# A change to a kernel

A Trainium2 kernel in raw Bass. Each change is traced through the code before it is run; then its result is given, and at the end why.

## The inputs

From the reference program:

~~~python
kernel_name = 'mk_conv_attn_hybrid_d4_conv_nchw256_r2_570b21'
~~~

The reference program's inputs, by name, type and shape:

~~~text
x: float32 [4, 128, 32, 32]
L0_conv_Wq: float32 [128, 128]
L0_conv_Wk: float32 [128, 128]
L0_conv_Wv: float32 [128, 128]
L0_conv_bq: float32 [128]
L0_conv_bk: float32 [128]
L0_conv_bv: float32 [128]
L1_conv_dw_w: float32 [3, 128, 1, 3, 3]
L1_conv_dw_b: float32 [3, 128]
L1_conv_pw_w: float32 [3, 384, 128]
L1_conv_pw_b: float32 [3, 384]
L1_conv_pos_w: float32 [3, 128, 1, 3, 3]
L1_conv_pos_b: float32 [3, 128]
L1_conv_fusion_w: float32 [128, 384]
L1_conv_fusion_b: float32 [128]
L2_attn_WQ: float32 [128, 128]
L2_attn_WK: float32 [128, 128]
L2_attn_WV: float32 [128, 128]
L2_ffn_gate_w: float32 [128, 16]
L2_ffn_gate_b: float32 [16]
L2_ffn_w1: float32 [16, 128, 256]
L2_ffn_w2: float32 [16, 128, 256]
L2_ffn_w3: float32 [16, 256, 128]
L3_attn_edge_index: int32 [2, 32768]
L3_attn_edge_attr: float32 [32768, 3]
L3_attn_Wq: float32 [128, 128]
L3_attn_bq: float32 [128]
L3_attn_Wk: float32 [128, 128]
L3_attn_bk: float32 [128]
L3_attn_Wv: float32 [128, 128]
L3_attn_bv: float32 [128]
L3_attn_Wo: float32 [128, 128]
L3_attn_bo: float32 [128]
L3_attn_We: float32 [3, 8]
L3_attn_be: float32 [8]
L3_ffn_router_w: float32 [8, 128]
L3_ffn_w1: float32 [8, 128, 128]
L3_ffn_b1: float32 [8, 128]
L3_ffn_w2: float32 [8, 128, 128]
L3_ffn_b2: float32 [8, 128]
~~~

## The kernel

This version passes the check below. Parts that the changes do not touch are left out, as marked.

~~~python
import struct
from contextlib import ExitStack
import concourse.bass as bass
from concourse import mybir
F32 = mybir.dt.float32
BF16 = mybir.dt.bfloat16
U16 = mybir.dt.uint16
U32 = mybir.dt.uint32
I32 = mybir.dt.int32
ALU = mybir.AluOpType
ACT = mybir.ActivationFunctionType
AX = mybir.AxisListType
P = 128
B, C, H, W = 4, 128, 32, 32
N = H * W
TILES = B * N // P
HEADS, HD = 8, 16
# ... lines 18 to 31 left out
        for sem in self.sems:
# ... lines 33 to 35 left out
class Chain:
    def __init__(self, eng, sem, base=0):
        self.eng, self.sem, self.base, self.n = eng, sem, base, 0
    def __call__(self, ins):
        self.n += 1
        ins.then_inc(self.sem, 1)
        self.eng.wait_ge(self.sem, self.base + self.n)
# ... lines 43 to 47 left out
def at(t, i):
    if len(t.shape) == 3:
        return t[:, bass.ds(i, 1), :].rearrange("p o n -> p (o n)")
    return t[:, bass.ds(i, 1), :, :].rearrange("p o a n -> p (o a) n")
class Machine:
    def __init__(self, nc, ctx, ins):
        self.nc, self.ctx, self.ins = nc, ctx, ins
        self.xc = self.sb("x_channels", [P, B, N], F32)
        self.tt = self.xc[:].rearrange("p b (t c) -> p (b t) c", c=C)
        self.xnT = self.sb("normalised_channels", [P, B, N], F32)
        self.ident = self.sb("ident", [P, P], F32)
        self.identb = self.sb("identb", [P, P], BF16)
        self.sums_out, self.sums_in, self.inverse_out, self.inverse_in, self.gathered = (
            nc.alloc_semaphore(x) for x in ("sums_out", "sums_in", "inverse_out", "inverse_in", "gathered"))
# ... lines 62 to 64 left out
    def sb(self, name, shape, dt, ctx=None):
        return (ctx or self.ctx).enter_context(self.nc.sbuf_tensor(name, shape, dt))
    def psum(self, name, shape, ctx):
        return ctx.enter_context(self.nc.psum_tensor(f"{name}_bank", shape, F32))
    def sem(self, name, ctx):
        return ctx.semaphore(name)
# ... lines 71 to 73 left out
        zeroed, made, loaded = (m.sem(f"i_{x}", ctx) for x in ("zeroed", "made", "loaded"))
        block = ctx.enter_context(nc.Block())
        @block.sync
        def _(sp):
            sp.dma_start(m.xc[:], m.ins["x"].rearrange("b c h w -> c b (h w)")).then_inc(loaded, 16)
            sp.wait_ge(loaded, 16)
        @block.gpsimd
        def _(pool):
            pool.memset(m.ident[:], 0.0).then_inc(zeroed, 1)
            pool.memset(m.identb[:], 0.0).then_inc(zeroed, 1)
            pool.wait_ge(zeroed, 2)
            for one in (m.ident, m.identb):
                pool.affine_select(out=one[:], in_=one[:], compare_op=ALU.not_equal, fill=1.0, base=0,
                                   pattern=[[-1, P]], channel_multiplier=1).then_inc(made, 1)
            pool.wait_ge(made, 2)
def group_norm(m, name, out_of, eps=1e-5):
    nc = m.nc
    with Stage(nc) as ctx:
        sb = lambda n, s, dt=F32: m.sb(f"{name}_{n}", s, dt, ctx)
        group, stats, mv, moments = sb("group", [P, P]), sb("stats", [P, B * 2, 6]), sb("mv", [P, B, 2]), sb("moments", [P, 2, B])
        gm, rstd, tmp, epsb = sb("gm", [P, 2, B]), sb("rstd", [P, B]), sb("tmp", [P, B]), sb("eps", [P, 1])
        ps = m.psum(f"{name}_ps", [P, 2 * B], ctx)
        loaded, ready, summed, rooted, dve_step = (m.sem(f"{name}_{x}", ctx) for x in ("loaded", "ready", "summed", "rooted", "dve"))
        block = ctx.enter_context(nc.Block())
        @block.sync
        def _(sp):
            sp.dma_start(group[:], m.ins["c_group"]).then_inc(loaded, 16)
        @block.tensor
        def _(pe):
            pe.wait_ge(loaded, 16)
            pe.wait_ge(ready, 1)
            pe.matmul(ps[:], group[:], flat(moments[:]), start=True, stop=True).then_inc(summed, 1)
        @block.scalar
        def _(act):
            act.wait_ge(ready, 2)
            act.activation(tmp[:], rstd[:], ACT.Sqrt, bias=epsb[:]).then_inc(rooted, 1)
# ... lines 110 to 133 left out
def token_norm(m, name, keep=None, collected=None, beside=None, eps=1e-5):
    nc = m.nc
    G = 4
    GROUPS = TILES // G
    with Stage(nc) as ctx:
        sb = lambda n, s, dt=F32: m.sb(f"{name}_{n}", s, dt, ctx)
        xn = keep if keep is not None else sb("xn", [P, TILES, C])[:]
        stats, mv = sb("stats", [P, TILES, 6]), sb("mv", [P, TILES, 2])
        root, rstd, epsb = sb("root", [P, TILES]), sb("rstd", [P, TILES]), sb("eps", [P, 1])
        got = [sb(f"got{i}", [P, TILES, C]) for i in range(2)] if collected is not None else None
        ps = [m.psum(f"{name}_ps{i}", [P, G * P], ctx) for i in range(2)]
        beside_sync, beside_vector, beside_scalar, beside_tensor = beside(ctx) if beside else [None] * 4
        added, spread, ready, rooted, normed, turned, taken, dve_step = (
            m.sem(f"{name}_{x}", ctx) for x in ("added", "spread", "ready", "rooted", "normed", "turned", "taken", "dve"))
        block = ctx.enter_context(nc.Block())
        @block.sync
        def _(sp):
            if collected is not None:
                for g in range(GROUPS):
                    for i in range(2):
                        rows = collected.y[i * TILES * P:(i + 1) * TILES * P, :].rearrange("(p t) c -> p t c", t=TILES)
                        sp.dma_start(got[i][:, g * G:(g + 1) * G, :], rows[:, g * G:(g + 1) * G, :]).then_inc(m.fetched[g], 16)
            if beside:
                beside_sync(sp)
# ... lines 158 to 201 left out
        def _(pe):
            for g in range(GROUPS):
                if beside:
                    beside_tensor(pe, g)
                if g >= 2:
                    pe.wait_ge(taken, g - 1)
                pe.wait_ge(normed, G * (g + 1))
                for t in range(G):
                    last = pe.transpose(ps[g % 2][:, t * P:(t + 1) * P], xn[:, g * G + t, :], m.ident[:])
                last.then_inc(turned, 1)
def one_head_attention(m, name, wq, wk, wv, bq, bk, bv, scale, causal, routed=None, search=None):
    nc = m.nc
    T = N // P
    with Stage(nc) as ctx:
        sb = lambda n, s, dt=F32: m.sb(f"{name}_{n}", s, dt, ctx)
# ... lines 217 to 234 left out
        block = ctx.enter_context(nc.Block())
# ... lines 236 to 255 left out
            pool.tensor_copy(xs[:], m.xnT[:, 0, :]).then_inc(S["staged"], 1)
# ... lines 257 to 260 left out
                pool.tensor_copy(xs[:], m.xnT[:, b, :]).then_inc(S["staged"], 1)
# ... lines 262 to 269 left out
            def project(b, i):
                pe.wait_ge(S["staged"], b + 1)
                if not isinstance(b, int) or b > 0:
                    pe.wait_ge(S["exped"], b * T - 1 + i)
                    if causal:
                        pe.wait_ge(S["masked"], b * T - 1 + i)
                for h in range(2):
                    last = pe.matmul(s_ps[i][:, h * 512:(h + 1) * 512], w[:, i, :], xs[:, h * 512:(h + 1) * 512], start=True, stop=True)
                last.then_inc(S["qk_made"], 1)
# ... lines 279 to 385 left out
                dve.tensor_tensor(tile, r_ps[:, 0:P], tile, ALU.add).then_inc(S["added"], 1)
# ... lines 387 to 444 left out
def turn_activations(m, name, out=None):
    nc = m.nc
    G = 4
    with Stage(nc) as ctx:
        ps = [m.psum(f"{name}_ps{i}", [P, G * P], ctx) for i in range(4)]
        turned, taken, stored = (m.sem(f"{name}_{x}", ctx) for x in ("turned", "taken", "stored"))
        block = ctx.enter_context(nc.Block())
# ... lines 452 to 454 left out
        def _(pe):
            for g in range(GROUPS):
                if g >= 4:
                    pe.wait_ge(taken, g - 3)
                for t in range(G):
                    last = pe.transpose(ps[g % 4][:, t * P:(t + 1) * P], m.tt[:, g * G + t, :], m.ident[:])
                last.then_inc(turned, 1)
        @block.vector
        def _(dve):
            for g in range(GROUPS):
                dve.wait_ge(turned, g + 1)
                dve.tensor_copy(flat_x[:, g * G * P:(g + 1) * G * P], ps[g % 4][:]).then_inc(taken, 1)
        if out is not None:
            @block.sync
            def _(sp):
                for b in range(B):
                    sp.wait_ge(taken, (b + 1) * GROUPS // B)
                    sp.dma_start(out[b].rearrange("c h w -> c (h w)"), m.xc[:, b, :]).then_inc(stored, 16)
                sp.wait_ge(stored, B * 16)
# ... lines 474 to 481 left out
class HeadsFirst:
    def __init__(self, m, ctx, name, scratch, bias_parts=None):
# ... lines 484 to 486 left out
        self.cleared, self.biased = (m.nc.alloc_semaphore(f"{name}_{x}") for x in ("cleared", "biased"))
        self.qk_loaded, self.v_loaded = ([m.nc.alloc_semaphore(f"{name}_{x}_loaded{s}") for s in range(2)] for x in ("qk", "v"))
    def clear(self, pool):
        last = STACK + (6 if self.bias_parts is not None else 3)
# ... lines 491 to 511 left out
class HeadsEarly:
    def __init__(self, m, ctx, name, n, scratch):
# ... lines 514 to 516 left out
        self.cleared = m.nc.alloc_semaphore(f"{name}_cleared")
# ... lines 518 to 536 left out
def many_heads_attention(m, name, n, scratch, out, scale, bias_parts=None, ahead=None, early=None, first=None, later=()):
    nc = m.nc
    TN, CH = min(P, n), min(512, n)
    T, NH, NC = n // TN, n // CH, n // CH
# ... lines 541 to 548 left out
    G = R if whole else 1
# ... lines 550 to 556 left out
    SUMS = 4 * n // P
    with Stage(nc) as ctx:
        sb = lambda nm, s, dt=F32: m.sb(f"{name}_{nm}", s, dt, ctx)
# ... lines 560 to 569 left out
            spread, inverse, wide = sb("spread", [P, SUMS]), sb("inverse", [P, SUMS]), [sb(f"wide{i}", [P, n]) for i in range(2)]
# ... lines 571 to 577 left out
        scored, exped, mixed, kept, dve_step = (m.sem(f"{name}_{x}", ctx) for x in ("scored", "exped", "mixed", "kept", "dve"))
# ... lines 579 to 584 left out
        block = ctx.enter_context(nc.Block())
# ... lines 586 to 853 left out
        self.loaded = m.sem(f"scale{i}_loaded", ctx)
# ... lines 855 to 862 left out
def conv_head_inputs(m, name, sizes, scratch, padded, taps, ins, first):
# ... lines 864 to 866 left out
    FULL = N
    with Stage(nc) as ctx:
        sb = lambda nm, s, dt=F32: m.sb(f"{name}_{nm}", s, dt, ctx)
        weights = [ScaleWeights(m, ctx, i, ins) for i in range(3)]
        ROOM = max(FULL, B * (sizes[1] + 2) * sizes[1])
        src, pos = [sb(f"src{i}", [P, FULL]) for i in range(2)], [sb(f"pos{i}", [P, ROOM]) for i in range(2)]
# ... lines 873 to 882 left out
        block = ctx.enter_context(nc.Block())
        def size_of(r):
            i = ROUNDS[r][0]
            n = N if i < 2 else B * sizes[2] ** 2
            TN = min(P, sizes[i] ** 2)
# ... lines 888 to 905 left out
        def tokens(t, r, gaps=False):
# ... lines 907 to 934 left out
        def _(pool):
            for p in range(2):
                pool.memset(v[:, p, :].rearrange("p (t d) -> p t d", d=SLOT)[:, :, HD:SLOT], 1.0).then_inc(ones, 1)
            pool.wait_ge(ones, 2)
            first.clear(pool)
# ... lines 940 to 1015 left out
        def _(dve):
# ... lines 1017 to 1048 left out
            def pool_by_two(i):
                step = Chain(dve, pool_step, 2 * i)
                size, half, fine, coarse = sizes[i], sizes[i] // 2, padded[i], padded[i + 1]
# ... lines 1052 to 1086 left out
def head_inputs(m, name, scratch, first, wq, wk, wv, bq, bk, bv, k_scale):
    nc = m.nc
    n, T, CH = N, N // P, 512
    NC = n // CH
    with Stage(nc) as ctx:
        sb = lambda nm, s, dt=F32: m.sb(f"{name}_{nm}", s, dt, ctx)
        src = sb("src", [P, n])
# ... lines 1094 to 1098 left out
        ones, loaded, staged, qk_made, v_made, qk_kept, taken, cast, left, split, stored = (
            m.sem(f"{name}_{z}", ctx) for z in ("ones", "loaded", "staged", "qk_made", "v_made", "qk_kept", "taken", "cast", "left", "split", "stored"))
        block = ctx.enter_context(nc.Block())
# ... lines 1102 to 1127 left out
        def _(pool):
            for p in range(2):
                pool.memset(v[:, p, :].rearrange("p (t d) -> p t d", d=SLOT)[:, :, HD:SLOT], 1.0).then_inc(ones, 1)
            pool.wait_ge(ones, 2)
            first.clear(pool)
# ... lines 1133 to 1162 left out
        def _(dve):
            dve.sem_inc(taken, 1)
            dve.sem_inc(stored, 96)
            def split_batch(b, further):
# ... lines 1167 to 1172 left out
                bias = bvs[:].rearrange("p (o h d) -> p o h d", o=1, d=HD).broadcast_to((P, T, HEADS, HD))
# ... lines 1174 to 1183 left out
class Picks:
    def __init__(self, m, ctx, name, n_experts):
        self.one_hot = [m.sb(f"{name}_pick{i}", [P, TILES, n_experts], F32, ctx) for i in range(2)]
        self.weight = m.sb(f"{name}_weight", [P, TILES, 2], F32, ctx)
        self.slots = [m.sb(f"{name}_slots{i}", [P, TILES], U32, ctx) for i in range(2)]
def route(m, name, n_experts, gate, gate_bias, picks, combine=None, combineT=None):
    nc = m.nc
    E = n_experts
    with Stage(nc) as ctx:
        sb = lambda nm, s, dt=F32: m.sb(f"{name}_{nm}", s, dt, ctx)
        gw, gb, logits, iota = sb("gw", [P, E]), sb("gb", [P, E]), sb("logits", [P, TILES, E]), sb("iota", [P, E])
        top, index, indexf = sb("top", [P, TILES, 8]), sb("index", [P, TILES, 8], U32), sb("indexf", [P, TILES, 2])
        gap, odds, weight = sb("gap", [P, TILES]), sb("odds", [P, TILES]), picks.weight
        ps = m.psum(f"{name}_ps", [P, TILES, E], ctx)
        dT_ps = [m.psum(f"{name}_d{i}", [P, 512], ctx) for i in range(2)] if combineT is not None else None
        loaded, made, counted, compared, exped, combined, turned, taken, dve_step = (
            m.sem(f"{name}_{x}", ctx) for x in ("loaded", "made", "counted", "compared", "exped", "combined", "turned", "taken", "dve"))
        block = ctx.enter_context(nc.Block())
        n_loads = 2 if gate_bias is not None else 1
        @block.sync
        def _(sp):
            sp.dma_start(gw[:], gate).then_inc(loaded, 16)
            if gate_bias is not None:
                sp.dma_start(gb[:], gate_bias.rearrange("(o e) -> o e", o=1).broadcast_to((P, E))).then_inc(loaded, 16)
        @block.gpsimd
        def _(pool):
            pool.iota(iota[:], pattern=[[1, E]], base=0, channel_multiplier=0, allow_small_or_imprecise_dtypes=True).then_inc(counted, 1)
# ... lines 1211 to 1225 left out
        def _(act):
            act.wait_ge(compared, 1)
            act.activation(odds[:], gap[:], ACT.Exp).then_inc(exped, 1)
        @block.vector
        def _(dve):
# ... lines 1231 to 1249 left out
            numbers = iota[:].rearrange("p (o e) -> p o e", o=1).broadcast_to((P, TILES, E))
# ... lines 1251 to 1273 left out
def aim_spare(pool, zeros, zeroed, cleared, k):
# ... lines 1275 to 1279 left out
    pool.iota(zeros[:, :, C:C + 1], pattern=[[P, STEP_TILES]], base=SPARE + k * STEP_TILES * P, channel_multiplier=1,
              allow_small_or_imprecise_dtypes=True).then_inc(zeroed, 1)
# ... lines 1282 to 1287 left out
class EdgeSearch:
    CHUNK, KEYS = 2048, N // P
    def __init__(self, m, ctx, targets, attributes):
# ... lines 1291 to 1296 left out
        self.dram = m.nc.dram_tensor("edges_targets", [self.edges], U16, kind="Internal").ap()
    def place(self, ctx):
        m, E, K = self.m, self.edges, self.KEYS
        sb = lambda nm, s, dt=F32: m.sb(f"edges_{nm}", s, dt, ctx)
# ... lines 1301 to 1303 left out
        self.spot, self.miss, self.best, self.index = sb("spot", [P, self.chunks, K]), sb("miss", [P, self.chunks, K]), sb("best", [P, K]), sb("index", [P, K], U32)
        self.loaded, self.packed, self.sent, self.keyed, self.keys_set, self.searched, self.indexed, self.ones, self.dve_step = (
            m.sem(f"edges_{x}", ctx) for x in ("loaded", "packed", "sent", "keyed", "keys_set", "searched", "indexed", "ones", "dve"))
# ... lines 1307 to 1330 left out
        step = Chain(dve, self.dve_step)
# ... lines 1332 to 1350 left out
    def choose(self, dve):
        step = Chain(dve, self.dve_step, self.steps)
# ... lines 1353 to 1362 left out
def edge_bias(m, name, ctx, search, we, be, bias_parts):
    K = EdgeSearch.KEYS
    sb = lambda nm, s, dt=F32: m.sb(f"{name}_{nm}", s, dt, ctx)
    rows, rowsT, wb = search.rows, sb("rowsT", [4, N]), sb("wb", [4, HEADS])
    bias, rest, parts = sb("bias", [HEADS, N]), sb("rest", [HEADS, N]), sb("parts", [HEADS, 3, N], BF16)
    ps, b_ps = m.psum(f"{name}_ps", [P, N], ctx), m.psum(f"{name}_b", [P, N], ctx)
    weighted, masked, turned, kept, summed, biased, cast, left, split, stored = (
# ... lines 1370 to 1421 left out
def attend_and_route(m, name, wq, wk, wv, scale, routed, weights, gate, gate_bias):
    nc = m.nc
    T, E = N // P, 16
    with Stage(nc) as ctx:
        sb = lambda n, s, dt=F32: m.sb(f"{name}_{n}", s, dt, ctx)
# ... lines 1427 to 1431 left out
        stats, mv = sb("stats", [P, TILES, 6]), sb("mv", [P, TILES, 2])
        root, rstd, shift, epsb = sb("root", [P, T]), sb("rstd", [P, T]), sb("shift", [P, T]), sb("eps", [P, 1])
        xT = sb("xT", [P, N])
        gw, gb, logits = sb("gw", [P, E]), sb("gb", [P, E]), sb("logits", [P, T, E])
        top, index, indexf = sb("top", [P, T, 8]), sb("index", [P, T, 8], U32), sb("indexf", [P, T, 2])
        gap, odds, weight = sb("gap", [P, T]), sb("odds", [P, T]), sb("weight", [P, T, 2])
        numbers, segment, sixteen = sb("numbers", [P, E]), sb("segment", [P, E, T]), sb("sixteen", [P, E])
        one_hot, both = [sb(f"one_hot{i}", [P, E, T]) for i in range(2)], sb("both", [P, E, T])
        after, ones = sb("after", [P, P]), sb("ones", [P, P])
        filled, place, older = sb("filled", [P, E, T]), sb("place", [P, E, T]), sb("older", [P, E, T])
        count, room, last_shift, base = [sb(f"count{i}", [P, E]) for i in range(2)], [sb(f"room{i}", [P, E]) for i in range(2)], sb("last_shift", [P, E]), sb("base", [P, 1])
# ... lines 1443 to 1449 left out
        x_ps = m.psum(f"{name}_x", [P, 512], ctx)
        logits_ps, total_ps, within_ps = (x_ps[:, i * P:(i + 1) * P] for i in range(3))
        loaded, projected, proj_kept, scored, maxed, exped, masked, turned, turn_kept, mixed, added, dve_step = (
            m.sem(f"{name}_{x}", ctx) for x in ("loaded", "projected", "proj_kept", "scored", "maxed", "exped", "masked", "turned",
                                                "turn_kept", "mixed", "added", "dve"))
        spread, measured, rooted, shifted, normed, doubled, x_turned, x_taken, logits_made, compared, odds_made, weighed, armed, picked, counted, placed = (
            m.sem(f"{name}_{x}", ctx) for x in ("spread", "measured", "rooted", "shifted", "normed", "doubled", "x_turned", "x_taken", "logits_made",
                                                "compared", "odds_made", "weighed", "armed", "picked", "counted", "placed"))
# ... lines 1458 to 1503 left out
        def _(pe):
            def project(b, c):
# ... lines 1506 to 1527 left out
            def turn(g):
                b, t = divmod(g, T)
                pe.wait_ge(masked, g + 1)
                if g >= 1:
                    pe.wait_ge(turn_kept, g)
                if t == 4 or g == 0:
                    pe.wait_ge(proj_kept, 6 * min(b + 2, B) if g else 6)
                for j in range(t + 1):
                    last = pe.transpose(t_ps[:, j, :], prob[g % 2][:, j * P:(j + 1) * P], m.ident[:])
                last.then_inc(turned, 1)
# ... lines 1538 to 1594 left out
        def _(act):
# ... lines 1596 to 1614 left out
            def take_root(f):
                act.wait_ge(measured, (f + 1) * T)
                if f >= 1:
                    act.wait_ge(shifted, f)
                act.activation(root[:], mv[:, f * T:(f + 1) * T, 1], ACT.Sqrt, bias=epsb[:]).then_inc(rooted, 1)
            def normalise(f, first, end):
                act.wait_ge(shifted, f + 1)
                for t in range(first, end):
                    act.activation(rows[:, f * T + t, 0, 0:C], m.tt[:, f * T + t, :], ACT.Identity, bias=shift[:, t:t + 1], scale=rstd[:, t:t + 1]).then_inc(normed, 1)
# ... lines 1624 to 1631 left out
            def take_odds(f):
                act.wait_ge(compared, f + 1)
                act.activation(odds[:], gap[:], ACT.Exp).then_inc(odds_made, 1)
# ... lines 1635 to 1680 left out
        def _(dve):
# ... lines 1682 to 1703 left out
            def measure(g):
                dve.wait_ge(added, g + 1)
                dve.bn_stats(stats[:, g, :], m.tt[:, g, :]).then_inc(spread, 1)
                dve.wait_ge(spread, g + 1)
                dve.bn_aggr(mv[:, g, :], stats[:, g, :]).then_inc(measured, 1)
            def find_shift(f):
                dve.wait_ge(rooted, f + 1)
                dve.wait_ge(measured, (f + 1) * T)
                if f >= 1:
                    dve.wait_ge(normed, f * T)
                then(dve.reciprocal(rstd[:], root[:]))
                dve.scalar_tensor_tensor(out=shift[:], in0=mv[:, f * T:(f + 1) * T, 0], scalar=-1.0, in1=rstd[:], op0=ALU.mult, op1=ALU.mult).then_inc(shifted, 1)
            def choose(f):
# ... lines 1717 to 1807 left out
def routed_experts(m, name, n_experts, weights, routed):
# ... lines 1809 to 1812 left out
    with Stage(nc) as ctx:
# ... lines 1814 to 1816 left out
        xT, gate, hidT, w_now = pairs("xT", [P, P]), pairs("gate", [P, HC, P]), pairs("hidT", [P, HC, P]), pairs("w_now", [P, 2 * hidden])
        x_ps, h_ps, y_ps = ([m.psum(f"{name}_{x}{i}", [P, 512], ctx) for i in range(2)] for x in ("xp", "hp", "yp"))
        x_in, y_out = [m.sem(f"{name}_x_in{q}", ctx) for q in range(CHUNKS)], m.y_out
        x_turned, x_kept, opened, gated, made, mixed, y_kept, aimed, w_kept = (
# ... lines 1821 to 1824 left out
        def _(sp):
            for q in range(CHUNKS):
                sp.dma_start(xs[:, q * CHUNK:(q + 1) * CHUNK, :], x_tiles[:, q * CHUNK:(q + 1) * CHUNK, :]).then_inc(x_in[q], 16)
            for i in range(1, STEPS):
                for q in range(CHUNKS):
                    sp.wait_ge(y_kept, 2 + (i - 1) * ST + (q + 1) * CHUNK)
                    sp.dma_start(xs[:, q * CHUNK:(q + 1) * CHUNK, :], x_tiles[:, i * ST + q * CHUNK:i * ST + (q + 1) * CHUNK, :]).then_inc(x_in[q], 16)
        @block.gpsimd
        def _(pool):
            for i in range(STEPS):
                for j in range(ST):
                    pool.wait_ge(y_kept, 3 + i * ST + j)
                    pool.indirect_dma_start(out=routed.y, out_offset=bass.IndirectOffsetOnAxis(ap=aims[:, j:j + 1], axis=0),
                                            in_=ys[:, j, :], in_offset=None).then_inc(y_out[j // CHUNK], 16)
            for q in range(CHUNKS):
                pool.wait_ge(y_out[q], 16 * CHUNK * STEPS)
# ... lines 1841 to 1874 left out
        def _(act):
            act.sem_inc(x_kept, 2)
            for i in range(STEPS):
# ... lines 1878 to 1881 left out
                def open_gate(j):
                    act.wait_ge(opened, i * ST + j + 3)
                    act.wait_ge(made, i * ST + j + 1)
                    act.activation(gate[j % 2][:].rearrange("p k t -> p (k t)"), h_ps[j % 2][:, 0:hidden], ACT.Silu).then_inc(gated, 1)
                def keep_weights(j):
                    expert = act.value_load(routed.tile_expert[0:1, i * ST + j:i * ST + j + 1], min_val=0, max_val=E - 1)
                    act.wait_ge(opened, i * ST + j + 1)
                    act.activation(w_now[j % 2][:], w12[:, bass.ds(expert, 1), :].rearrange("p o h -> p (o h)"), ACT.Copy).then_inc(w_kept, 1)
# ... lines 1890 to 1896 left out
        def _(dve):
            dve.sem_inc(made, 2)
            dve.sem_inc(y_kept, 2)
            for i in range(STEPS):
                def make(j):
                    dve.wait_ge(gated, i * ST + j + 1)
                    dve.wait_ge(mixed, i * ST + j + 1)
                    dve.tensor_tensor(hidT[j % 2][:].rearrange("p k t -> p (k t)"), gate[j % 2][:].rearrange("p k t -> p (k t)"), h_ps[j % 2][:, hidden:2 * hidden], ALU.mult).then_inc(made, 1)
                def keep_y(j):
# ... lines 1906 to 1913 left out
                    dve.tensor_scalar(ys[:, j, :], y_ps[j % 2][:, 0:C], xs[:, j, C + 1:C + 2], None, ALU.mult).then_inc(y_kept, 1)
# ... lines 1915 to 1919 left out
def gelu_experts(m, name, n_experts, w1, b1, w2, b2, combine, combineT, xn):
    nc = m.nc
    E, TG = n_experts, 4
    GROUPS = TILES // TG
    with Stage(nc) as ctx:
# ... lines 1925 to 1930 left out
        loaded, staged, opened, made, mixed, biased, bias_added, added = (
            m.sem(f"{name}_{x}", ctx) for x in ("loaded", "staged", "opened", "made", "mixed", "biased", "bias_added", "added"))
        block = ctx.enter_context(nc.Block())
        @block.sync
        def _(sp):
            sp.dma_start(w1s[:], w1.rearrange("e c h -> c e h")).then_inc(loaded, 16)
            sp.dma_start(w2s[:], w2.rearrange("e h c -> h e c")).then_inc(loaded, 16)
            sp.dma_start(b1s[:], b1).then_inc(loaded, 16)
            sp.dma_start(b2s[:], b2).then_inc(loaded, 16)
        @block.tensor
        def _(pe):
            pe.wait_ge(loaded, 64)
            with pe.Fori(0, GROUPS) as g:
                x = m.xnT[:].rearrange("p b n -> p (b n)")[:, bass.ds(g * 512, 512)]
                pe.wait_ge(staged, g + 1)
# ... lines 1946 to 1948 left out
                last.then_inc(biased, 1)
                def closing(e):
                    pe.wait_ge(made, g * E + e + 1)
                    pe.wait_ge(added, 2 + g * E + e - 1)
# ... lines 1953 to 1955 left out
                for e in range(E):
                    if e >= 2:
                        pe.wait_ge(made, g * E + e - 1)
# ... lines 1959 to 1963 left out
        def _(act):
            act.wait_ge(loaded, 64)
            with act.Fori(0, GROUPS) as g:
                for e in range(E):
                    act.wait_ge(opened, g * E + e + 1)
                    if e >= 2:
                        act.wait_ge(mixed, g * E + e - 1)
                    act.activation(hid[e % 2][:], h_ps[e % 2][:], ACT.Gelu, bias=b1s[:, e:e + 1]).then_inc(made, 1)
        @block.vector
        def _(dve):
            dve.sem_inc(added, 2)
            dve.sem_inc(bias_added, 2)
            def stage_share(g):
                dve.tensor_copy(share[:], combineT[:, bass.ds(g, 1), :].rearrange("p o n -> p (o n)")).then_inc(staged, 1)
            def add_group(g, further):
                group = m.tt[:, bass.ds(g * TG, TG), :]
                dve.wait_ge(biased, g + 1)
                dve.tensor_tensor(group, group, b_ps[:].rearrange("p (t c) -> p t c", c=C), ALU.add).then_inc(bias_added, 1)
                dve.wait_ge(bias_added, 2 * g + 3)
                dve.tensor_tensor(group, group, xn[:, bass.ds(g * TG, TG), :], ALU.add).then_inc(bias_added, 1)
# ... lines 1984 to 1986 left out
                for e in range(E):
                    dve.wait_ge(mixed, g * E + e + 1)
                    dve.wait_ge(added, 2 + g * E + e)
                    for t in range(TG):
                        tile = m.tt[:, bass.ds(g * TG + t, 1), :].rearrange("p o c -> p (o c)")
                        weight = combine[:, bass.ds(g * TG + t, 1), e:e + 1].rearrange("p o e -> p (o e)")
                        last = dve.scalar_tensor_tensor(out=tile, in0=o_ps[e % 2][:, t * P:(t + 1) * P], scalar=weight, in1=tile, op0=ALU.mult, op1=ALU.add)
                    last.then_inc(added, 1)
            stage_share(0)
            with dve.Fori(0, GROUPS - 1) as g:
                add_group(g, True)
            add_group(GROUPS - 1, False)
class Ahead:
    def __init__(self, plain, padded):
        self.plain, self.padded = plain, padded
        self.loads = len(plain) + 8 * len(padded)
    def clear(self, pool, zeroed):
        for to, _ in self.padded:
            pool.memset(to[:], 0.0).then_inc(zeroed, 1)
    def load(self, sp, zeroed, loaded):
        for to, dram in self.plain:
            sp.dma_start(to, dram).then_inc(loaded, 16)
        sp.wait_ge(zeroed, len(self.padded))
        for to, rows in self.padded:
            for half in range(2):
                for j in range(4):
# ... lines 2013 to 2059 stand in the diff
    first_row, last_row = (rows * t - 1) // factor, (rows * t + rows) // factor
    return range(max(0, first_row) * side // P, min(last, last_row * side) // P + 1)
def fuse_and_norm(m, name, outs, wp, up2, up4, fbb, eps=1e-5):
    nc = m.nc
    T = N // P
    with Stage(nc) as ctx:
        sb = lambda nm, s, dt=F32: m.sb(f"{name}_{nm}", s, dt, ctx)
        f = [sb(f"f{i}", [P, 3, C]) for i in range(2)]
        xn, stats, mv = [sb(f"xn{i}", [P, T, C]) for i in range(2)], sb("stats", [P, TILES, 6]), sb("mv", [P, TILES, 2])
        root, rstd, epsb = sb("root", [P, TILES]), sb("rstd", [P, TILES]), sb("eps", [P, 1])
        f_ps = m.psum(f"{name}_f", [P, 4, C], ctx)
        ps = [m.psum(f"{name}_ps{i}", [P, T, C], ctx) for i in range(2)]
        x_ps = [m.psum(f"{name}_x{i}", [P, 512], ctx) for i in range(2)]
        projected, kept, fused, added, spread, measured, rooted, normed, turned, taken, dve_step = (
            m.sem(f"{name}_{x}", ctx) for x in ("projected", "kept_", "fused", "added", "spread", "measured", "rooted", "normed", "turned", "taken", "dve"))
        block = ctx.enter_context(nc.Block())
        @block.tensor
        def _(pe):
            def project(b):
                if b >= 1:
                    pe.wait_ge(kept, 2 * b)
                for k in range(2):
                    for half in range(2):
                        pe.matmul(f_ps[:, k, :], outs[1][:, half, b, k * P:(k + 1) * P], wp[1][:, half, :], start=(half == 0), stop=(half == 1))
                for half in range(2):
                    last = pe.matmul(f_ps[0:64, 2, :], outs[2][:, half, b, :], wp[2][:, half, :], start=(half == 0), stop=(half == 1))
                last.then_inc(projected, 1)
            def fuse(b):
                if b >= 2:
                    pe.wait_ge(added, b - 1)
                for t in range(T):
                    cols = slice(t * P, (t + 1) * P)
                    pe.matmul(ps[b % 2][:, t, :], m.xc[:, b, cols], m.ident[:], start=True, stop=False)
# ... lines 2093 to 2100 left out
            def turn(b):
                for h in range(2):
                    if b >= 1:
                        pe.wait_ge(taken, 2 * b + h - 1)
                    pe.wait_ge(normed, b * T + 4 * h + 4)
                    for t in range(4):
                        last = pe.transpose(x_ps[h][:, t * P:(t + 1) * P], xn[b % 2][:, 4 * h + t, :], m.ident[:])
                    last.then_inc(turned, 1)
# ... lines 2109 to 2117 left out
        def _(act):
            def take(b):
                for h in range(2):
                    act.wait_ge(turned, 2 * b + h + 1)
                    act.activation(m.xnT[:, b, h * 512:(h + 1) * 512], x_ps[h][:], ACT.Copy).then_inc(taken, 1)
            for b in range(B):
                act.wait_ge(measured, b + 1)
                act.activation(root[:, b * T:(b + 1) * T], mv[:, b * T:(b + 1) * T, 1], ACT.Sqrt, bias=epsb[:]).then_inc(rooted, 1)
# ... lines 2126 to 2129 left out
        def _(dve):
            step = Chain(dve, dve_step)
            step(dve.memset(epsb[:], eps))
            def keep(b):
# ... lines 2134 to 2138 left out
            def add(b):
                dve.wait_ge(fused, b + 1)
                dve.tensor_tensor(m.tt[:, b * T:(b + 1) * T, :], ps[b % 2][:], fbb[:].rearrange("p (o c) -> p o c", o=1).broadcast_to((P, T, C)), ALU.add).then_inc(added, 1)
            def measure(b):
                dve.wait_ge(added, b + 1)
                for t in range(b * T, (b + 1) * T):
                    dve.bn_stats(stats[:, t, :], m.tt[:, t, :]).then_inc(spread, 1)
                dve.wait_ge(spread, (b + 1) * T)
                for t in range(b * T, (b + 1) * T):
                    last = dve.bn_aggr(mv[:, t, :], stats[:, t, :])
                last.then_inc(measured, 1)
            def normalise(b):
                tiles = slice(b * T, (b + 1) * T)
                dve.wait_ge(measured, b + 1)
                dve.wait_ge(rooted, b + 1)
                if b >= 2:
                    dve.wait_ge(turned, 2 * b - 2)
                step(dve.reciprocal(rstd[:, tiles], root[:, tiles]))
                for t in range(T):
                    g = b * T + t
                    dve.tensor_scalar(xn[b % 2][:, t, :], m.tt[:, g, :], mv[:, g, 0:1], rstd[:, g:g + 1], ALU.subtract, ALU.mult).then_inc(normed, 1)
# ... lines 2160 to 2166 left out
def scaled_attention_block(m, ins):
    nc = m.nc
    sizes = (H, H // 2, H // 4)
    with ExitStack() as outer:
        scratch = [HeadScratch(nc, f"scale{i}", s * s) for i, s in enumerate(sizes)]
        first = HeadsFirst(m, outer, "scale0", scratch[0])
        with Stage(nc) as ctx:
# ... lines 2174 to 2177 left out
            with nc.Block() as block:
                @block.sync
                def _(sp):
                    for i in range(3):
                        for j, kind in enumerate(("dw", "pos")):
                            sp.dma_start(taps[i][:, j, 0:9], ins[f"L1_conv_{kind}_w"][i].rearrange("c o y x -> c (o y x)")).then_inc(tap_loaded, 16)
                            sp.dma_start(taps[i][:, j, 9:10], ins[f"L1_conv_{kind}_b"][i].rearrange("(c o) -> c o", o=1)).then_inc(tap_loaded, 16)
                    sp.wait_ge(tap_loaded, 12 * 16)
                @block.gpsimd
                def _(pool):
                    for one in padded:
                        pool.memset(one[:], 0.0).then_inc(bordered, 1)
                    pool.wait_ge(bordered, 3)
# ... lines 2191 to 2194 left out
        early = [None] + [HeadsEarly(m, outer, f"scale{i}", sizes[i] ** 2, scratch[i]) for i in (1, 2)]
        for i, s in enumerate(sizes):
            if i == 2:
                wp = [m.sb(f"fuse_w{i}", [P, 2, C], F32, outer) for i in range(3)]
                up2, up4, fb = m.sb("up2", [P, 2, N], F32, outer), m.sb("up4", [64, N], F32, outer), m.sb("fb", [P, C], F32, outer)
                fusion_w = ins["L1_conv_fusion_w"]
                ahead = Ahead([(up2[:], ins["c_up2"].rearrange("(k p) n -> p k n", p=P)), (up4[:], ins["c_up4"]),
                               (fb[:], ins["L1_conv_fusion_b"].rearrange("(o c) -> o c", o=1).broadcast_to((P, C)))],
                              [(wp[j], fusion_w[j * C:(j + 1) * C, :]) for j in range(3)])
            many_heads_attention(m, f"heads{i}", s * s, scratch[i], outs[i], HD ** -0.5, ahead=ahead if i == 2 else None,
                                 early=early[i], first=first if i == 0 else None, later=early[1:] if i == 0 else ())
        fuse_and_norm(m, "fuse", outs, wp, up2, up4, fb)
def hybrid_kernel(nc, ins, out):
    with ExitStack() as ctx:
        m = Machine(nc, ctx, ins)
        make_identities(m)
        search = EdgeSearch(m, ctx, ins["targets"], ins["attributes"])
        routed = Routed(m, ctx)
        group_norm(m, "gn0", lambda b: (m.xc[:, b, :], m.xnT[:, b, :]))
        one_head_attention(m, "attn0", *(ins[f"L0_conv_{x}"] for x in ("Wq", "Wk", "Wv", "bq", "bk", "bv")), 1.0, False, routed=routed, search=search)
        scaled_attention_block(m, ins)
        with ExitStack() as layer:
            weights = ExpertWeights(m, layer, 16, 2 * C, ins["L2_ffn_w1"], ins["L2_ffn_w2"], ins["L2_ffn_w3"])
            attend_and_route(m, "attn2", ins["L2_attn_WQ"], ins["L2_attn_WK"], ins["L2_attn_WV"], C ** -0.5, routed, weights, ins["L2_ffn_gate_w"], ins["L2_ffn_gate_b"])
            routed_experts(m, "experts2", 16, weights, routed)
        bias_parts = nc.dram_tensor("bias_parts", [3, HEADS, N], BF16, kind="Internal").ap()
        beside = lambda ctx: edge_bias(m, "edges", ctx, search, ins["L3_attn_We"], ins["L3_attn_be"], bias_parts)
        token_norm(m, "ln4", collected=routed, beside=beside)
        with ExitStack() as layer:
            heads_out = m.sb("heads_out", [P, 2, B, N], F32, layer)
            scratch = HeadScratch(nc, "edge", N)
            first = HeadsFirst(m, layer, "edge", scratch, bias_parts)
            head_inputs(m, "in3", scratch, first, *(ins[f"L3_attn_{x}"] for x in ("Wq", "Wk", "Wv", "bq", "bk", "bv")), k_scale=HD ** -0.5)
# ... lines 2228 to 2239 stand in the diff
    import numpy as np
    def line(fine):
        at_ = (np.arange(fine) + 0.5) / factor - 0.5
        weight = np.maximum(0.0, 1.0 - np.abs(at_[None, :] - np.arange(fine // factor)[:, None]))
        return weight / weight.sum(0, keepdims=True)
    return np.kron(line(H), line(W)).astype(np.float32)
def kernel(**inputs):
    import numpy as np
    from concourse import bacc
    from concourse.bass_utils import run_bass_kernel_spmd
    arrays = {name: np.asarray(a) for name, a in inputs.items()}
    for name in ("L0_conv_Wq", "L0_conv_Wk", "L0_conv_Wv", "L2_attn_WQ", "L2_attn_WK", "L2_attn_WV", "L1_conv_fusion_w", "L3_ffn_router_w", "L3_ffn_b1"):
        arrays[name] = arrays[name].T
    arrays["L1_conv_pw_w"] = arrays["L1_conv_pw_w"].transpose(0, 2, 1)
    arrays["targets"] = arrays.pop("L3_attn_edge_index")[1, ::-1]
    arrays["attributes"] = arrays.pop("L3_attn_edge_attr")[::-1]
    arrays["c_group"] = np.kron(np.eye(C // 4), np.full((4, 4), 0.25)).astype(np.float32)
    arrays["c_after"] = -np.tril(np.ones((P, P), np.float32))
    arrays["c_tril"] = np.tril(np.ones((P, P), np.float32))
    arrays["c_up2"], arrays["c_up4"] = spreading_matrix(2), spreading_matrix(4)
    nc = bacc.Bacc("TRN2", target_bir_lowering=False, num_devices=1)
    ins = {}
    for name in arrays:
        arrays[name] = np.ascontiguousarray(arrays[name])
        ins[name] = nc.dram_tensor(name, arrays[name].shape, mybir.dt.from_np(arrays[name].dtype), kind="ExternalInput").ap()
    out = nc.dram_tensor("out", (B, C, H, W), F32, kind="ExternalOutput").ap()
    hybrid_kernel(nc, ins, out)
    return run_bass_kernel_spmd(nc, [arrays], core_ids=[0]).results[0]["out"]
~~~

## The check

Each version is built for the chip and then run in the instruction-level simulator with its race detector on. The run must end, and the outputs must be finite and agree with the reference within bounds. A version can fail by a data race, a semaphore race, a deadlock, NaN or inf, wrong values, a read of memory that it has not written, or a refusal by the build. The simulator fills memory that was never written with NaN and refuses most reads of bytes that still belong to an earlier tile.

## Change 1, to the kernel above

~~~diff
--- before.py
+++ after.py
@@ -2013,47 +2013,164 @@
                     first = half * 64 + j * HD
                     sp.dma_start(to[j * SLOT:j * SLOT + HD, half, :], rows[first:first + HD, :]).then_inc(loaded, 16)
         sp.wait_ge(loaded, self.loads * 16)
-def output_projection(m, name, heads_out, wp, bob):
+def project_and_route(m, name, heads_out, wp, bob, n_experts, gate, combine, combineT, xn, eps=1e-5):
     nc = m.nc
-    T = N // P
+    T, E = N // P, n_experts
     with Stage(nc) as ctx:
         sb = lambda nm, s, dt=F32: m.sb(f"{name}_{nm}", s, dt, ctx)
-        src, total = [sb(f"src{i}", [P, 2, N]) for i in range(2)], [sb(f"total{i}", [P, T, C]) for i in range(2)]
+        stats, mv = sb("stats", [P, TILES, 6]), sb("mv", [P, TILES, 2])
+        root, rstd, shift, epsb = sb("root", [P, TILES]), sb("rstd", [P, TILES]), sb("shift", [P, TILES]), sb("eps", [P, 1])
+        gw, iota, logits = sb("gw", [P, E]), sb("iota", [P, E]), sb("logits", [P, T, E])
+        top, index, indexf = sb("top", [P, T, 8]), sb("index", [P, T, 8], U32), sb("indexf", [P, T, 2])
+        gap, odds, weight, one_hot = sb("gap", [P, T]), sb("odds", [P, T]), sb("weight", [P, T, 2]), [sb(f"one_hot{i}", [P, T, E]) for i in range(2)]
         ps = [m.psum(f"{name}_ps{i}", [P, T, C], ctx) for i in range(2)]
-        staged, made, taken, added = (m.sem(f"{name}_{x}", ctx) for x in ("staged", "made", "taken", "added"))
+        x_ps = m.psum(f"{name}_x", [P, 2, 512], ctx)
+        logits_ps, d_ps = m.psum(f"{name}_l", [P, T, E], ctx), m.psum(f"{name}_d", [P, 512], ctx)
+        loaded, counted, biased, made, added, spread, measured, rooted, shifted, normed, turned, taken = (
+            m.sem(f"{name}_{x}", ctx) for x in ("loaded", "counted", "biased", "made", "added", "spread", "measured", "rooted", "shifted", "normed", "turned", "taken"))
+        judged, compared, exped, combined, d_turned, d_taken, dve_step = (
+            m.sem(f"{name}_{x}", ctx) for x in ("judged", "compared", "exped", "combined", "d_turned", "d_taken", "dve"))
         block = ctx.enter_context(nc.Block())
+        numbers = iota[:].rearrange("p (o e) -> p o e", o=1).broadcast_to((P, T, E))
+        @block.sync
+        def _(sp):
+            sp.dma_start(gw[:], gate).then_inc(loaded, 16)
+        @block.gpsimd
+        def _(pool):
+            for b in range(B):
+                tiles = m.tt[:, b * T:(b + 1) * T, :]
+                pool.tensor_tensor(tiles, tiles, bob[:].rearrange("p (o c) -> p o c", o=1).broadcast_to((P, T, C)), ALU.add).then_inc(biased, 1)
+            pool.iota(iota[:], pattern=[[1, E]], base=0, channel_multiplier=0, allow_small_or_imprecise_dtypes=True).then_inc(counted, 1)
+        @block.tensor
+        def _(pe):
+            def project(b):
+                if b >= 2:
+                    pe.wait_ge(added, b - 1)
+                for t in range(T):
+                    for half in range(2):
+                        last = pe.matmul(ps[b % 2][:, t, :], heads_out[:, half, b, t * P:(t + 1) * P], wp[:, half, :], start=(half == 0), stop=(half == 1))
+                last.then_inc(made, 1)
+            def turn(b):
+                for h in range(2):
+                    if b >= 1:
+                        pe.wait_ge(taken, 2 * b + h - 1)
+                    pe.wait_ge(normed, b * T + 4 * h + 4)
+                    for t in range(4):
+                        last = pe.transpose(x_ps[:, h, t * P:(t + 1) * P], xn[:, b * T + 4 * h + t, :], m.ident[:])
+                    last.then_inc(turned, 1)
+            def judge(b):
+                pe.wait_ge(loaded, 16)
+                pe.wait_ge(taken, 2 * b + 2)
+                if b >= 1:
+                    pe.wait_ge(compared, b)
+                for t in range(T):
+                    last = pe.matmul(logits_ps[:, t, :], m.xnT[:, b, t * P:(t + 1) * P], gw[:], start=True, stop=True)
+                last.then_inc(judged, 1)
+            def turn_weights(b):
+                pe.wait_ge(combined, b + 1)
+                for h in range(2):
+                    if b or h:
+                        pe.wait_ge(d_taken, 2 * b + h)
+                    for t in range(4):
+                        last = pe.transpose(d_ps[0:E, t * P:(t + 1) * P], combine[:, b * T + 4 * h + t, :], m.ident[:])
+                    last.then_inc(d_turned, 1)
+            project(0)
+            project(1)
+            for b in range(B):
+                turn(b)
+                if b + 2 < B:
+                    project(b + 2)
+                judge(b)
+                if b >= 1:
+                    turn_weights(b - 1)
+            turn_weights(B - 1)
         @block.scalar
         def _(act):
-            act.sem_inc(made, 2)
-            with act.Fori(0, B // 2) as i:
-                for p in range(2):
-                    b = 2 * i + p
-                    act.wait_ge(made, b + 1)
-                    act.activation(src[p][:], heads_out[:, :, bass.ds(b, 1), :].rearrange("p h o n -> p (h o) n"), ACT.Copy).then_inc(staged, 1)
-        @block.tensor
-        def _(pe):
-            with pe.Fori(0, B // 2) as i:
-                for p in range(2):
-                    b = 2 * i + p
-                    pe.wait_ge(staged, b + 1)
-                    pe.wait_ge(taken, b + 1)
-                    for t in range(T):
-                        for half in range(2):
-                            last = pe.matmul(ps[p][:, t, :], src[p][:, half, t * P:(t + 1) * P], wp[:, half, :], start=(half == 0), stop=(half == 1))
-                    last.then_inc(made, 1)
+            def take_root(b):
+                act.wait_ge(measured, b + 1)
+                act.activation(root[:, b * T:(b + 1) * T], mv[:, b * T:(b + 1) * T, 1], ACT.Sqrt, bias=epsb[:]).then_inc(rooted, 1)
+            def normalise(b):
+                act.wait_ge(shifted, b + 1)
+                for g in range(b * T, (b + 1) * T):
+                    act.activation(xn[:, g, :], m.tt[:, g, :], ACT.Identity, bias=shift[:, g:g + 1], scale=rstd[:, g:g + 1]).then_inc(normed, 1)
+            def take(b):
+                for h in range(2):
+                    act.wait_ge(turned, 2 * b + h + 1)
+                    act.activation(m.xnT[:, b, h * 512:(h + 1) * 512], x_ps[:, h, :], ACT.Copy).then_inc(taken, 1)
+            def take_odds(b):
+                act.wait_ge(compared, b + 1)
+                act.activation(odds[:], gap[:], ACT.Exp).then_inc(exped, 1)
+            for b in range(B):
+                take_root(b)
+                normalise(b)
+                take(b)
+                if b >= 1:
+                    take_odds(b - 1)
+            take_odds(B - 1)
         @block.vector
         def _(dve):
-            dve.sem_inc(taken, 2)
-            dve.sem_inc(added, 2)
-            with dve.Fori(0, B // 2) as i:
-                for p in range(2):
-                    b = 2 * i + p
-                    dve.wait_ge(made, b + 3)
-                    dve.wait_ge(added, b + 1)
-                    dve.tensor_tensor(total[p][:], ps[p][:], bob[:].rearrange("p (o c) -> p o c", o=1).broadcast_to((P, T, C)), ALU.add).then_inc(taken, 1)
-                    dve.wait_ge(taken, b + 3)
-                    tokens = at(m.xc, b)
-                    dve.tensor_tensor(tokens, tokens, total[p][:].rearrange("p t c -> p (t c)"), ALU.add).then_inc(added, 1)
+            step = Chain(dve, dve_step)
+            step(dve.memset(epsb[:], eps))
+            def measure(b):
+                tiles = slice(b * T, (b + 1) * T)
+                dve.wait_ge(made, b + 1)
+                dve.wait_ge(biased, b + 1)
+                dve.tensor_tensor(m.tt[:, tiles, :], m.tt[:, tiles, :], ps[b % 2][:], ALU.add).then_inc(added, 1)
+                dve.wait_ge(added, b + 1)
+                for t in range(b * T, (b + 1) * T):
+                    dve.bn_stats(stats[:, t, :], m.tt[:, t, :]).then_inc(spread, 1)
+                dve.wait_ge(spread, (b + 1) * T)
+                for t in range(b * T, (b + 1) * T):
+                    last = dve.bn_aggr(mv[:, t, :], stats[:, t, :])
+                last.then_inc(measured, 1)
+            def find_shift(b):
+                tiles = slice(b * T, (b + 1) * T)
+                dve.wait_ge(rooted, b + 1)
+                dve.wait_ge(measured, b + 1)
+                step(dve.reciprocal(rstd[:, tiles], root[:, tiles]))
+                dve.scalar_tensor_tensor(out=shift[:, tiles], in0=mv[:, tiles, 0], scalar=-1.0, in1=rstd[:, tiles], op0=ALU.mult, op1=ALU.mult).then_inc(shifted, 1)
+            def choose(b):
+                dve.wait_ge(judged, b + 1)
+                step(dve.tensor_copy(logits[:], logits_ps[:]))
+                for t in range(T):
+                    last = dve.max(top[:, t, :], logits[:, t, :])
+                step(last)
+                if b >= 1:
+                    dve.wait_ge(exped, b)
+                dve.tensor_tensor(gap[:], top[:, :, 1], top[:, :, 0], ALU.subtract).then_inc(compared, 1)
+                for t in range(T):
+                    last = dve.max_index(index[:, t, :], top[:, t, :], logits[:, t, :])
+                step(last)
+                step(dve.tensor_copy(indexf[:], index[:, :, 0:2]))
+                dve.wait_ge(counted, 1)
+                for i in range(2):
+                    last = dve.tensor_tensor(one_hot[i][:], numbers, indexf[:, :, i:i + 1].broadcast_to((P, T, E)), ALU.is_equal)
+                step(last)
+            def weigh(b):
+                dve.wait_ge(exped, b + 1)
+                step(dve.tensor_scalar(weight[:, :, 1], odds[:], 1.0, None, ALU.add))
+                step(dve.reciprocal(weight[:, :, 0], weight[:, :, 1]))
+                step(dve.tensor_tensor(weight[:, :, 1], weight[:, :, 0], odds[:], ALU.mult))
+                for i in range(2):
+                    last = dve.tensor_tensor(one_hot[i][:], one_hot[i][:], weight[:, :, i:i + 1].broadcast_to((P, T, E)), ALU.mult)
+                step(last)
+                dve.tensor_tensor(combine[:, b * T:(b + 1) * T, :], one_hot[0][:], one_hot[1][:], ALU.add).then_inc(combined, 1)
+            def take_weights(b):
+                for h in range(2):
+                    dve.wait_ge(d_turned, 2 * b + h + 1)
+                    dve.tensor_copy(combineT[:, 2 * b + h, :], d_ps[0:E, :]).then_inc(d_taken, 1)
+            measure(0)
+            find_shift(0)
+            for b in range(B):
+                if b + 1 < B:
+                    measure(b + 1)
+                choose(b)
+                if b + 1 < B:
+                    find_shift(b + 1)
+                weigh(b)
+                if b >= 1:
+                    take_weights(b - 1)
+            take_weights(B - 1)
 def coarse_chunks(t, factor):
     side, rows = W // factor, P // W
     last = side * side - 1
@@ -2228,12 +2345,9 @@
             wo, bo = m.sb("wo", [P, 2, C], F32, layer), m.sb("bo", [P, C], F32, layer)
             ahead = Ahead([(bo[:], ins["L3_attn_bo"].rearrange("(o c) -> o c", o=1).broadcast_to((P, C)))], [(wo, ins["L3_attn_Wo"])])
             many_heads_attention(m, "heads3", N, scratch, heads_out, 1.0, bias_parts, ahead, first=first)
-            output_projection(m, "project", heads_out, wo, bo)
-        with ExitStack() as layer:
             combine, combineT = m.sb("combine3", [P, TILES, 8], F32, layer), m.sb("combineT3", [8, TILES // 4, 512], F32, layer)
             xn = m.sb("xn5", [P, TILES, C], F32, layer)
-            token_norm(m, "ln5", keep=xn[:])
-            route(m, "route3", 8, ins["L3_ffn_router_w"], None, Picks(m, layer, "pick3", 8), combine, combineT)
+            project_and_route(m, "route3", heads_out, wo, bo, 8, ins["L3_ffn_router_w"], combine, combineT, xn)
             gelu_experts(m, "experts3", 8, ins["L3_ffn_w1"], ins["L3_ffn_b1"], ins["L3_ffn_w2"], ins["L3_ffn_b2"], combine, combineT, xn)
         turn_activations(m, "to_channels", out)
 def spreading_matrix(factor):
~~~

### Trace

1. The diff, hunk by hunk.
- `output_projection` becomes `project_and_route`. The ACT staging copies `src`, the `total` buffers and the `Fori` loops go. New PSUM is `ps` x2 `[P,8,128]`, `x_ps [P,2,512]`, `logits_ps [P,8,8]` and `d_ps [P,512]`. New SBUF covers statistics, routing and one-hot buffers. There are 19 new semaphores, and Pool adds the bias and runs `iota`.
- The call site keeps `heads_out`, `wo` and `bo` in the same layer as `combine`, `combineT` and `xn`. `token_norm`, `route` and `Picks` are dropped there.

2. PSUM space. `ps` takes 4 KiB each, so 4 banks. `x_ps` takes 2 banks, and `logits_ps` and `d_ps` one each if padded to banks. That is 8 banks of 8. The passing `route` with E=8 already places a 1 KiB tensor ahead of 2 KiB transposing tensors, and matmul outputs there need single banks. The sum just fits.

3. SBUF space. `heads_out` is 2*4*1024*4 = 32 KiB, `xn` 16 KiB, `combineT` 8*512*4 = 16 KiB and `combine` 1 KiB. The rest of the layer (`HeadsFirst`, lines 484 to 486) is left out, so the total cannot be formed. The freed `src` and `total` were 16 KiB and 8 KiB.

4. Operands. Pool's `tensor_tensor(tiles, tiles, bob...)` touches SBUF only, as the Trainium skill's PSUM page demands of GpSimd. DVE's `measure` has one PSUM input, `ps[b % 2]`, within the limit of one. `pe.transpose(d_ps[0:E, ...], combine[...], m.ident[:])` takes [128,8] to [8,128]. Each `ps` slice gets a contiguous pair start/stop, so a later `start` in the bank clears bits only of closed groups.

5. Who writes what is read? `bo` and `wo` come through `ahead` in the preceding stage. `gw` is covered by `pe.wait_ge(loaded, 16)`, `iota` by `dve.wait_ge(counted, 1)`, and `epsb` by the `step` before any `measured`. `m.tt` for batch b is written by Pool and then DVE, with `dve.wait_ge(biased, b + 1)` between. These are all covered.

6. Is `ps` reused safely? project(2) waits added >= 1, and the measure(0) increment follows its read of `ps[0]`. project(3) waits added >= 2. This is ordered.

7. Is `x_ps` reused safely? turn(1) h=0 waits taken >= 1 and h=1 waits taken >= 2. turn(3) waits 5 and 6. Each is the earlier take of the same half. `logits_ps` is rewritten in judge(b) after compared >= b, and that increment follows the completed copy of batch b-1.

8. `gap` and `odds`: choose(1) writes `gap` after exped >= 1. take_odds(1) writes `odds` after compared >= 2, which DVE reaches only after the chained steps of weigh(0). These are ordered too.

9. The engines are independent streams, so their orders must be run together. The first trips are:
- PE: project0, project1, turn0, project2, judge0, turn1, project3, judge1, turn_weights0, turn2, judge2, turn_weights1, and so on.
- ACT: root0, norm0, take0, root1, norm1, take1, odds0, root2, norm2, take2, odds1, and so on.
- DVE: measure0, shift0, measure1, choose0, shift1, weigh0, measure2, choose1, shift2, weigh1, take_weights0, and so on.

10. First batch. made=1 and biased=1 let measure(0) run, so measured=1, rooted=1, shifted=1 and normed=8. turn(0) gives turned=2 and take(0) gives taken=2. project(2) passes on added=1, and judge(0) gives judged=1. DVE does measure(1) (added=2) and choose(0) (compared=1). ACT root(1) gives rooted=2, shift(1) gives shifted=2, and normed reaches 16.

11. Second batch. turn(1) gives turned=4 and take(1) gives taken=4. ACT then runs take_odds(0), since compared=1, and exped=1. DVE weigh(0) passes and combined=1. PE runs project(3) on added=2, then judge(1) on taken=4 and compared=1, so judged=2. DVE does measure(2) with made=3, then choose(1) with exped=1, and compared=2. ACT root(2) passes, shift(2) gives shifted=3, and norm(2) takes normed to 24.

12. Can all three go on from here? PE is in turn_weights(0). `pe.wait_ge(combined, b + 1)` is met. Half h=0 has no `d_taken` wait, so it transposes and d_turned=1. Half h=1 meets `if b or h: pe.wait_ge(d_taken, 2 * b + h)`, which asks for d_taken >= 1. The only increment is in DVE's `take_weights`, and take_weights(0) stands after weigh(1).

13. DVE is at weigh(1), `dve.wait_ge(exped, b + 1)`, asking for exped >= 2. exped is 1, and the second increment is take_odds(1). In the ACT loop, `take_odds(b - 1)` for 1 comes in trip b=2, after `take(2)`.

14. ACT is in take(2), h=0, at `act.wait_ge(turned, 2 * b + h + 1)`, asking for turned >= 5. turned is 4. The fifth increment is in PE's turn(2), which comes after turn_weights(0) in PE's order.

15. The cycle is therefore closed. PE waits on d_taken from DVE, DVE waits on exped from ACT, and ACT waits on turned from PE. Does anything else raise one of them? No `sem_inc` is in the new function, and each of the three has a single producer line. Could PE's pull-ahead help? The Trainium skill's TensorE page lets only weight loads move ahead; matmuls stay in program order, and turn(2) lies behind a semaphore wait in PE's own stream. With one `d_ps` bank, the second half cannot proceed without the DVE copy. Timing has no part in this, so it happens on every schedule.

16. Remaining places. `combineT[:, 2 * b + h, :]` indexes 0..7, matching the 512-token groups of `gelu_experts`. `m.xnT` is filled in the same token order. `gw` keeps the old `[P, E]` layout. No value fault appears there.

17. Weighing. The build has an unseen SBUF total as a small risk. No unordered access was found before the stop. The three-engine wait cycle at turn_weights(0) h=1, weigh(1) and take(2) is certain. The forecast is a hang in the new stage, with d_taken=0, exped=1 and turned=4.

Verdict before the run: it deadlocks (chance of passing: 3 in 100).

### Result

The version deadlocked.

~~~text
DeadlockException: Deadlock detected!
simulate(): machine quiescent with 33 timeline(s) still parked — deadlock:
  core 0 I-19834: parked on SemWait { wait: SyncWait { sync_type: semaphore, id: 156, ant_name: Some("route3_d_taken"), wait_mode: sem_ge_imm, wait_value: Some(1), wait_reg: None }, receive_overhead_ns: 29 }
  core 0 I-19963: parked on SemWait { wait: SyncWait { sync_type: semaphore, id: 149, ant_name: Some("route3_turned"), wait_mode: sem_ge_imm, wait_value: Some(5), wait_reg: None }, receive_overhead_ns: 8 }
[cut]
~~~

## Trying a fix

Step 15 found this cycle. The message's `route3_d_taken` wait for 1 is PE in `turn_weights(0)`, h=1; its `route3_turned` wait for 5 is ACT in `take(2)`. The DVE wait is likely in the cut part. `take_weights(b - 1)` must precede `weigh(b)`.

~~~diff
--- before.py
+++ after.py
@@ -2168,7 +2168,7 @@
                 if b + 1 < B:
                     find_shift(b + 1)
-                weigh(b)
                 if b >= 1:
                     take_weights(b - 1)
+                weigh(b)
             take_weights(B - 1)
 def coarse_chunks(t, factor):
~~~

`take_weights(0)` now needs only combined=1 and PE's own progress past `judge(1)`, so d_taken=2 frees `turn(2)`, then `take(2)`, `take_odds(1)` and `weigh(1)`. Trips 2 and 3 close the same way, and the final pair has no later work to hold up. Every count and buffer stays as it was. The remaining risk is an ordering or value fault that the deadlock hid, which seems small. Chance of passing: 88 in 100.

The patched version passed the check.

The run confirms that the stage drains and that orderings and values hold over all four batches in the simulator; the patched version was not run on a chip. One count in the text before the run was too high: PE needs only d_taken >= 1 to pass `turn_weights(0)` and reach `turn(2)`; d_taken >= 2 is first asked for in `turn_weights(1)`. The patch cures the fault with one move and keeps the whole change. It gives up some freedom: `weigh(b)` now waits behind the copies of batch b-1. By the code, ACT's `take_odds(b - 1)` ahead of `take(b)` would also open the cycle.

## Why change 1 failed

The rule comes from the code: each stream passes its waits in program order, and each count here has one producer, so a wait is met only if the path back through the producers' earlier waits never needs work that stands behind that same wait. A path that returns to an earlier point of the same engine is harmless: the `d_taken` copy itself waits on PE's `d_turned`. Before the change, normalisation and routing stood in separate stages, `token_norm` and `route`, so no routing wait stood in front of a later batch's `turn`.

On a chip. It would hang too, since the Trainium skill's page on debugging hangs names an unsatisfiable set of semaphore waits as a cause.

The trace in hindsight. Steps 12 to 15 decided it, and they hold. Step 3 rested on left-out lines for the SBUF total, and step 2 assumed one-bank padding. The simulator ran this version, so the build accepted both space sums, which settles those doubts.

The failing run exercised the orderings only up to the stop, part-way into batch 2. The patched version ran to the end and passed, which bears out for the simulator the orderings of steps 6 to 8 and the values of step 16.

To carry over. When separate stages are fused into one block with software-pipelined loops on PE, ACT and DVE, write out each engine's issue order and follow every wait, buffer-reuse waits such as `d_taken` included, back through the producer's earlier waits. The order is free of wait cycles if no path needs work that stands behind the wait it started from.
